# A change to a kernel

A Trainium2 kernel in raw Bass. Each change is traced through the code before it is run; then its result is given, and at the end why.

## The inputs

From the reference program:

~~~python
kernel_name = 'mk_decoder_postln_d1_seqx_r4_7f9eba'
~~~

The reference program's inputs, by name, type and shape:

~~~text
x: float32 [32, 112, 256]
ctx_1024: float32 [32, 375, 256]
mask_BxSxS2_ff0: float32 [32, 112, 375]
L0_attn_norm1_w: float32 [256]
L0_attn_in_proj_w: float32 [1064, 256]
L0_attn_conv_w: float32 [544, 1, 4]
L0_attn_conv_b: float32 [544]
L0_attn_A_param: float32 [8, 16]
L0_attn_dt_bias: float32 [8]
L0_attn_D_skip: float32 [8]
L0_attn_out_proj_w: float32 [256, 512]
L0_attn_out_proj_b: float32 [256]
L0_attn_norm2_w: float32 [256]
L0_attn_fc1_w: float32 [1024, 256]
L0_attn_fc1_b: float32 [1024]
L0_attn_fc2_w: float32 [256, 1024]
L0_attn_fc2_b: float32 [256]
L0_xattn_ln_g: float32 [256]
L0_xattn_ln_b: float32 [256]
L0_xattn_cln_g: float32 [256]
L0_xattn_cln_b: float32 [256]
L0_xattn_Wq: float32 [256, 1024]
L0_xattn_Wkv: float32 [256, 128]
L0_xattn_Wout: float32 [1024, 256]
L0_xattn_W1: float32 [256, 2048]
L0_xattn_W2: float32 [1024, 256]
L0_ffn_w1: float32 [1024, 256]
L0_ffn_b1: float32 [1024]
L0_ffn_w2: float32 [256, 1024]
L0_ffn_b2: float32 [256]
~~~

## The kernel

This version passes the check below. Parts that the changes do not touch are left out, as marked.

~~~python
from contextlib import ExitStack
import numpy as np
import concourse.bass as bass
from concourse import mybir
FP32 = mybir.dt.float32
INT32 = mybir.dt.int32
FP16 = mybir.dt.float16
FP8 = mybir.dt.float8e4
ALU = mybir.AluOpType
ACT = mybir.ActivationFunctionType
B, S, D = 32, 112, 256
J = 375
# ... lines 13 to 20 left out
Q = 16
# ... lines 22 to 25 left out
HA, DH = 16, 64
KA = HA * DH // 128
JT, JP = 3, 125
# ... lines 29 to 34 left out
    def __init__(self, sem, per, first=0, apart=None):
        self.sem, self.per, self.first, self.apart = sem, per, first, apart
    def value(self, i, k):
        return i * self.per + (k + self.first)
def hold(eng, count, i, k=0, apart=None):
    v = count.value(i, k)
    if isinstance(v, int) and v <= 0:
        return
    eng.wait_ge(count.sem, v)
    if apart is not None:
        eng.sem_inc(apart, 1)
# ... lines 46 to 58 left out
def mixer(nc, ctx0, ident, i_in, x_dram, xm_dram, w):
    ctx = ExitStack()
    with ctx:
        def sb(name, shape, dt=FP32):
            return ctx.enter_context(nc.sbuf_tensor(name, shape, dt))
# ... lines 64 to 167 left out
        def bank(n):
            return PS[:, n, :]
# ... lines 170 to 174 left out
        def _(sp):
# ... lines 176 to 181 left out
            sp.dma_start(ident[:, :], w["ident"]).then_inc(i_in, 16)
# ... lines 183 to 198 left out
        def _(pe):
            def turn_tokens(i):
                pe.wait_ge(a_nv.sem, a_nv.value(i, a_nv.per))
                hold(pe, a_cv, i - 1, 3 * 4)
                for k in range(KD):
                    for b in range(GB):
                        last = pe.transpose(bank(2 + k)[:, b * S:(b + 1) * S], xs[:, b, k * 128:(k + 1) * 128], ident[0:S, 0:S])
# ... lines 206 to 234 left out
            def spread_roots(i):
                pe.wait_ge(a_rr.sem, a_rr.value(i, a_rr.per))
                for c in range(2):
                    for b in range(GB):
                        last = pe.matmul(bank(4 + c)[:, b * S:(b + 1) * S], rr[:, 2 * GB + c * GB + b:2 * GB + c * GB + b + 1].to_broadcast([S, 128]),
                                         ident[0:S, 0:S], start=True, stop=True)
# ... lines 241 to 247 left out
            def turn_u(i):
                pe.wait_ge(a_si.sem, a_si.value(i, a_si.per))
                for b in range(GB):
                    if b >= 2:
                        hold(pe, a_uTc, i, b - 1)
                    for k in range(KI):
                        last = pe.transpose(bank(b % 2)[0:S, k * 128:(k + 1) * 128], ua[:, k, b * S:(b + 1) * S], ident[:, :])
                    last.then_inc(a_uT.sem, 1)
            def scan(i):
# ... lines 257 to 270 left out
                for b in range(GB):
                    if b == 1:
                        hold(pe, b_gl, i - 1, KH)
                    for half, blocks in enumerate((range(0, 4), range(4, NQ))):
                        if b >= 2:
                            pe.wait_ge(b_mc.sem, b_mc.value(i, 2 * (b - 2) + half + 1))
                        for j in blocks:
                            for c in range(2):
                                rows = (j + 1) * Q
                                last = pe.matmul(bank(2 * (b % 2) + half)[0:rows, (j % 4) * 128:(j % 4 + 1) * 128],
                                                 Rb[:, c, b, j * S:j * S + rows], Lm[:, c, b * NQ + j, :, :],
# ... lines 282 to 295 left out
            def turn_mixed(i):
                pe.wait_ge(b_nv.sem, b_nv.value(i, b_nv.per))
                for k in range(KD):
                    for b in range(GB):
                        last = pe.transpose(bank(6 + k)[:, b * S:(b + 1) * S], xs[:, b, k * 128:(k + 1) * 128], ident[0:S, 0:S])
# ... lines 301 to 359 left out
        def _(act):
# ... lines 361 to 370 left out
            def scaled_a(i):
# ... lines 372 to 377 left out
                for b in range(GB):
                    act.activation(xs[:, b, :], token(i, b), ACT.Copy, scale=rr[:, b:b + 1]).then_inc(a_nv.sem, 1)
            def normed_a(i):
                act.wait_ge(a_xt.sem, a_xt.value(i, 1))
                hold(act, a_proj, i - 1, NT)
                for k in range(KD):
                    act.activation(xa[:, k, :], bank(2 + k)[:, 0:T], ACT.Copy, scale=n1w[:, k:k + 1]).then_inc(a_xn.sem, 1)
# ... lines 385 to 422 left out
            def turned_u(i):
                hold(act, b_y, i - 1, GB)
                for b in range(GB):
                    act.wait_ge(a_uT.sem, a_uT.value(i, b + 1))
                    act.activation(uT[:, b, :], bank(b % 2)[0:S, :], ACT.Copy).then_inc(a_uTc.sem, 1)
            def heads(i, part):
# ... lines 429 to 431 left out
                for n in range(4 * part, 4 * part + 4):
                    c, h = divmod(n, HM)
                    act.activation(Lm[:, c, :, h, :], Lp[:, c, :].rearrange("p (k l) -> p k l", l=Q), ACT.Copy,
                                   scale=hmask[:, h:h + 1]).then_inc(a_Lm.sem, 1)
            def normed_b(i):
                act.wait_ge(b_xt.sem, b_xt.value(i, 1))
                hold(act, b_f1, i - 1, KH)
                for k in range(KD):
                    act.activation(xb[:, k, :], bank(6 + k)[:, 0:T], ACT.Copy, scale=n2w[:, k:k + 1]).then_inc(b_hn.sem, 1)
# ... lines 441 to 473 left out
            act.activation(w_out[:, :, :], w_out[:, :, :], ACT.Copy, scale=0.25).then_inc(s_prep.sem, 1)
# ... lines 475 to 665 left out
        def _(pool):
            def chain(i):
# ... lines 668 to 670 left out
                mid = slice(HALF - 1, HALF + 1)
# ... lines 672 to 678 left out
                for k in range(1, HALF):
                    lo, hi = HALF - 1 - k, HALF + k
                    new, old = slice(lo, hi + 1, 2 * k + 1), slice(lo + 1, hi, 2 * k - 1)
# ... lines 682 to 755 left out
ROWS = 128
NP = HA // 2 * S // ROWS
STEPS = GB * NP
U = 2 * STEPS
NB = (NP + 1) // 2
SLOT = 4
MISC = (6, 7, 5)
SEATS = len(MISC)
XB = 2
RESULT, TOKENS, FINAL = (10, 11, 12), (20, 21, 22), (25, 26, 27)
CLN = 3 * JT + 1 + RSQRT
GH = GB // 2
TH = GH * S
HLN = 3 * GH + 1 + RSQRT
def schedule():
    at = {(p, s): [] for p in range(STEPS) for s in "XY"}
    for c in range(KD):
        for n in range(4):
            at[4 * c + n + 1, "Y"].append(("out", c, n))
    for n, s in enumerate("XY"):
        at[9, s].append(("back", n))
    for f in range(KH):
        at[W1_AT + f, "X"].append(("gate", f))
        at[W1_AT + f, "Y"].append(("value", f))
    for n, s in enumerate("XY"):
        at[18, s].append(("ftoken", n))
        at[24, s].append(("token", n))
        at[25, s].append(("down", n))
    for n in range(KH):
        at[20 + n // 2, "XY"[n % 2]].append(("up", n))
    for b, places in ((1, ((3, "X"), (4, "X"), (5, "X"), (6, "X"))), (2, ((10, "X"), (11, "X"), (12, "X"), (13, "X"))),
                      (3, ((17, "X"), (18, "X"), (19, "X"), (20, "X"))), (0, ((24, "X"), (25, "X"), (26, "X"), (27, "X")))):
        for place, piece in zip(places, (("turned", b, 0), ("turned", b, 1), ("kv", b), ("vback", b))):
            at[place].insert(0, piece)
    at[STEPS - 1, "Y"] += [("query", n) for n in range(KA)]
    return at
# ... lines 792 to 806 left out
class Seats:
# ... lines 808 to 812 left out
        self.body, self.per = self.places(body)
        self.last, _ = self.places([x for x in body if x not in AHEAD])
        self.base = [n0[k] - self.per[k] for k in range(SEATS)]
    def places(self, order):
        n, at = [0] * SEATS, {}
        for x in order:
            k = seat(x[1:] if x[0] == "start" else x)
            at[x] = n[k]
            n[k] += 1
        return at, n
# ... lines 823 to 848 left out
def attention(nc, ctx0, apart, ident, xm_dram, ctx_dram, mask_dram, out_dram, w):
    ctx = ExitStack()
    with ctx:
        def sb(name, shape, dt=FP32):
            return ctx.enter_context(nc.sbuf_tensor(name, shape, dt))
        def count(name, per, first=0):
# ... lines 855 to 877 left out
        cx = sb("x_cx", [JP, 2, JT, D])
# ... lines 879 to 881 left out
        va = sb("x_va", [JP, 2, JT, DH])
        mk = sb("x_mk", [ROWS, SLOT, J])
        pr = sb("x_pr", [ROWS, 2 * SLOT, J])
        mx = sb("x_mx", [ROWS, 2 * SLOT])
        sums = sb("x_sum", [ROWS, 2 * SLOT])
        rc = sb("x_rc", [ROWS, 2 * SLOT])
        pT = sb("x_pT", [JP, 8, JT, ROWS])
# ... lines 889 to 896 left out
        PS = ctx.enter_context(nc.psum_tensor("x_ps", [128, 8, 512], FP32))
# ... lines 898 to 907 left out
        l_mk = [count(f"x_lmk{n}", 16 * STEPS // SLOT) for n in range(SLOT)]
# ... lines 909 to 919 left out
        h_n = count("h_n", U)
        h_t = count("h_t", U)
        h_c = count("h_c", U)
# ... lines 923 to 943 left out
        def bank(n):
            return PS[:, n, :]
# ... lines 946 to 961 left out
        def batch(p):
            return p // NP * NB + p % NP // 2
        def half(ap, h):
            return ap[..., h * TH:(h + 1) * TH]
        def pair_of(h):
            return slice(GH * h, GH * h + GH)
# ... lines 968 to 975 left out
        @block.sync
        def _(sp):
            def masks(i, p):
                b, r = divmod(p, NP)
                hold(sp, h_m, i, 2 * (p - SLOT) + 2)
                src = mask_dram[i * GB + b, Q * r:Q * r + ROWS, :]
                sp.dma_start(mk[:, p % SLOT, :], src).then_inc(l_mk[p % SLOT].sem, 16)
            def contexts(i, b):
                sp.dma_start(cx[:, b % 2, :, :], ctx_dram[i * GB + b, :, :].rearrange("(t p) d -> p t d", p=JP)).then_inc(l_cx[b % 2].sem, 16)
            def tokens_in(i):
                sp.dma_start(X[:, i % XB, :, :], xm_dram[i * GB:(i + 1) * GB, :, :].rearrange("b s d -> s b d")).then_inc(l_x[i % XB].sem, 16)
            def group(it, first=False, last=False):
                for p in range(STEPS):
                    if p == 12 and not first and not last:
                        sp.wait_ge(o_s.sem, o_s.value(it, 0))
                        tokens_in(it + 1)
                    if p + 3 < STEPS:
                        masks(it, p + 3)
                    elif not last:
                        masks(it + 1, p + 3 - STEPS)
                    if p == 6:
                        filled(sp, it, ("turned", 1, 1))
                        contexts(it, 3)
                    if p == 13 and not last:
                        filled(sp, it, ("turned", 2, 1))
                        contexts(it + 1, 0)
                    if p == 20 and not last:
                        filled(sp, it, ("turned", 3, 1))
                        contexts(it + 1, 1)
                    if p == 26 and not last:
                        filled(sp, it, ("turned", 0, 1))
                        contexts(it + 1, 2)
                if not first:
                    result(it - 1)
            def result(i):
                sp.wait_ge(f_ln.sem, f_ln.value(i, LN))
                sp.dma_start(out_dram[i * GB:(i + 1) * GB, :, :].rearrange("b s d -> s b d"), fs[:, :, :]).then_inc(f_out.sem, 16)
            tokens_in(0)
            for dst, src in ((cols[:, :], w["x_cols"]), (wq[:, :, :], w["x_wq"])):
                sp.dma_start(dst, src).then_inc(l_q.sem, 16)
            contexts(0, 0)
            sp.dma_start(wkv[:, :, :], w["x_wkv"]).then_inc(l_kv.sem, 16)
            for p in range(3):
                masks(0, p)
            for dst, src in ((fw2[:, :, :], w["f_w2"]), (fb2[:, :], w["f_b2"])):
                sp.dma_start(dst, src).then_inc(l_down.sem, 16)
            contexts(0, 1)
            sp.dma_start(w1[:, :, :], w["x_w1"]).then_inc(l_w1.sem, 16)
            tokens_in(1)
            filled(sp, -1, ("turned", 0, 1))
            contexts(0, 2)
            for dst, src in ((w2[:, :, :], w["x_w2"]), (wo[:, :, :], w["x_wo"])):
                sp.dma_start(dst, src).then_inc(l_w2.sem, 16)
            for dst, src in ((fw1[:, :, :], w["f_w1"]), (fb1[:, :], w["f_b1"])):
                sp.dma_start(dst, src).then_inc(l_up.sem, 16)
            group(0, first=True)
            for it in range(1, NG - 1):
                group(it)
            group(NG - 1, last=True)
            for h in range(2):
                b0 = (NG - 1) * GB + GH * h
                sp.wait_ge(t_fl.sem, t_fl.value(h, HLN))
                sp.dma_start(out_dram[b0:b0 + GH, :, :].rearrange("b s d -> s b d"), fs[:, pair_of(h), :]).then_inc(t_out.sem, 16)
            sp.wait_ge(f_out.sem, f_out.value(NG - 1, 0))
            sp.wait_ge(t_out.sem, t_out.value(2, 0))
        @block.gpsimd
        def _(pool):
            pool.wait_ge(l_w2.sem, 2 * 16)
            pool.tensor_scalar(w2[:, :, :], w2[:, :, :], 0.5, None, ALU.mult).then_inc(s_half.sem, 1)
        @block.tensor
        def _(pe):
            def scores(i, p):
                b, r = divmod(p, NP)
                if p == 0:
                    for n in (KA - 2, KA - 1):
                        emptied(pe, i - 1, ("query", n))
                if r == 0:
                    emptied(pe, made_in(i, b), ("kv", b))
                hold(pe, h_m, i, 2 * p)
                for e in range(2):
# ... lines 1056 to 1067 stand in the diff
                    return
                pe.wait_ge(h_c.sem, h_c.value(i, 2 * p + 2))
                if r == 1:
                    emptied(pe, made_in(i, b), ("vback", b))
                    hold(pe, o_c, i, 2 * b)
                if r == 5:
                    pe.wait_ge(o_c.sem, o_c.value(i, 2 * b + 1))
                at, n, k = (r // 2 % 2) * 2 * ROWS, r % 2 + 1, batch(p) % 2
                for t in range(JT):
                    for e in range(2):
                        last = pe.matmul(bank(4)[DH * e:DH * e + DH, at:at + n * ROWS], va[:, b % 2, t, :], pT[:, 4 * k + e:4 * k + 2 * n:2, t, :],
                                         start=(t == 0), stop=(t == JT - 1))
                last.then_inc(h_o.sem, 1)
            def out_part(it, c, n):
                if n == 0:
                    emptied(pe, it - 1, ("value", KH - 1))
                    to, _ = vacant(pe, it, ("out", c, 3))
                if c == 0 and n == 2:
                    pe.wait_ge(o_c.sem, o_c.value(it, 0))
                to = bank(MISC[2])
                for m in range(4 * n, 4 * n + 4):
                    k, at = m % KA, slice(c * 128, (c + 1) * 128)
                    lhs, rhs = (w2[:, k, at], ff[:, k, :]) if m < KH else (wo[:, k, at], OT[:, (it - 1) % 2, :, k * S:(k + 1) * S])
                    last = pe.matmul(to[:, 0:T], lhs, rhs, start=(m == 0), stop=(m == KA + KH - 1))
                if n == 3:
                    last.then_inc(full[2].sem, 1)
            def up_tile(it, piece, weights, at, moving):
                to, done = vacant(pe, it, piece)
                for k in range(KD):
                    last = pe.matmul(to[:, 0:T], weights[:, k, at:at + 128], moving[:, k, :], start=(k == 0), stop=(k == KD - 1))
                last.then_inc(done, 1)
            def tokens(it, piece, src):
                to, done = vacant(pe, it, piece)
                k = piece[-1]
                for b in range(GB):
                    last = pe.transpose(to[:, b * S:(b + 1) * S], src[:, b, k * 128:(k + 1) * 128], ident[0:S, 0:S])
                last.then_inc(done, 1)
            def part(it, piece):
                kind, n = piece[0], piece[-1]
                if kind == "out":
                    out_part(it, piece[1], n)
                elif kind == "back":
                    if n == 0:
                        for c in range(KD):
                            emptied(pe, it, ("out", c, 3))
                    to, done = vacant(pe, it, piece)
                    for b in (2 * n, 2 * n + 1):
                        for c in range(KD):
                            at = (b % 2) * D + c * 128
                            last = pe.transpose(to[0:S, at:at + 128], oT[:, c, b * S:(b + 1) * S], ident[:, :])
                    last.then_inc(done, 1)
                elif kind == "token":
                    if n == 0:
                        pe.wait_ge(x_ln.sem, x_ln.value(it + 1, LN))
                    tokens(it, piece, xs)
                elif kind == "query":
                    if n == 0:
                        for k in range(KD):
                            emptied(pe, it, ("token", k))
                    up_tile(it, piece, wq, n * 128, xn)
                elif kind == "gate":
                    up_tile(it, piece, w1, HID + n * 128, xn)
                elif kind == "value":
                    up_tile(it, piece, w1, n * 128, xn)
                elif kind == "ftoken":
                    if n == 0:
                        pe.wait_ge(o_ln.sem, o_ln.value(it - 1, LN))
                    tokens(it, piece, x2)
                elif kind == "up":
                    if n == 0:
                        for k in range(KD):
                            emptied(pe, it, ("ftoken", k))
                    up_tile(it, piece, fw1, n * 128, fxn)
                elif kind == "down":
                    if n == 0:
                        for m in (KH - 2, KH - 1):
                            emptied(pe, it, ("up", m))
                    to, done = vacant(pe, it, piece)
                    for b in range(2):
                        at = (2 * n + b) * S
                        for k in range(KH):
                            last = pe.matmul(to[0:S, b * D:(b + 1) * D], hq[:, k, at:at + S], fw2q[:, k, :], start=(k == 0), stop=(k == KH - 1))
                    last.then_inc(done, 1)
                elif kind == "turned":
# ... lines 1152 to 1155 left out
                    for t in range(JT):
                        last = pe.transpose(to[:, t * JP:(t + 1) * JP], cx[:, b % 2, t, n * 128:(n + 1) * 128], ident[0:JP, 0:JP])
# ... lines 1158 to 1165 left out
                elif kind == "vback":
                    pe.wait_ge(c_v.sem, c_v.value(held_by(it, n), n + 1))
                    to, done = vacant(pe, it, piece)
                    for t in range(JT):
                        last = pe.transpose(to[0:JP, t * DH:(t + 1) * DH], vT[DH:2 * DH, t * JP:(t + 1) * JP], ident[DH:2 * DH, DH:2 * DH])
# ... lines 1171 to 1182 left out
            def end_out(h, c, k0, k1):
# ... lines 1184 to 1193 left out
                for m in range(k0, k1):
                    k, at = m % KA, slice(c * 128, (c + 1) * 128)
                    lhs, rhs = (w2[:, k, at], half(ff[:, k, :], h)) if m < KH else (wo[:, k, at], OT[:, (NG - 1) % 2, pair_of(h), k * S:(k + 1) * S])
# ... lines 1197 to 1199 left out
            def end_back(h):
# ... lines 1201 to 1205 left out
                for b in range(GH):
                    for c in range(KD):
                        at = b * D + c * 128
                        last = pe.transpose(bank(6)[0:S, at:at + 128], oT[:, c, (GH * h + b) * S:(GH * h + b + 1) * S], ident[:, :])
                last.then_inc(t_bk.sem, 1)
            def end_turn(h):
                to = bank((6, 5)[h])
                pe.wait_ge(t_ln.sem, t_ln.value(h, HLN))
                for k in range(KD):
                    for b in range(GH):
                        at = k * TH + b * S
                        last = pe.transpose(to[:, at:at + S], x2[:, GH * h + b, k * 128:(k + 1) * 128], ident[0:S, 0:S])
                last.then_inc(t_ft.sem, 1)
            def end_up(h, n0, n1):
                if n0 == 0:
                    pe.wait_ge(t_fx.sem, t_fx.value(h, 1))
                for n in range(n0, n1):
                    if h == 0 and n == 0:
                        pe.wait_ge(h_m.sem, h_m.value(NG - 1, U))
                    if h == 0 and n == 2:
                        pe.wait_ge(h_c.sem, h_c.value(NG - 1, U))
                    if KH * h + n >= 4:
                        pe.wait_ge(t_hq.sem, t_hq.value(h, n - 3))
                    for k in range(KD):
                        last = pe.matmul(bank(n % 4)[:, 0:TH], fw1[:, k, n * 128:(n + 1) * 128], half(fxn[:, k, :], h), start=(k == 0), stop=(k == KD - 1))
                    last.then_inc(t_up.sem, 1)
            def end_down(h):
                pe.wait_ge(t_hq.sem, t_hq.value(h, KH))
                if h == 0:
                    pe.wait_ge(o_c.sem, o_c.value(NG, 0))
                for b in range(GH):
                    at = (GH * h + b) * S
                    for k in range(KH):
                        last = pe.matmul(bank((4, 7)[h])[0:S, b * D:(b + 1) * D], hq[:, k, at:at + S], fw2q[:, k, :], start=(k == 0), stop=(k == KH - 1))
                last.then_inc(t_dn.sem, 1)
            def early(p):
                if p == 23:
                    end_out(0, 0, 0, KH)
                elif p == 24:
                    end_out(0, 0, KH, KH + KA)
                    end_out(0, 1, 0, KH)
                elif p == 25:
                    end_out(0, 1, KH, KH + KA)
                elif p == 27:
                    end_back(0)
                    end_out(1, 0, 0, KH)
            def parts(it, p, slot, first, last):
                if first and p == W1_AT and slot == "X":
                    pe.wait_ge(l_w1.sem, 16)
                for piece in AT[p, slot]:
                    if not (first and piece in BEHIND) and not (last and piece in AHEAD):
                        part(it, piece)
            pe.wait_ge(l_q.sem, 2 * 16)
            for k in range(KD):
                part(-1, ("token", k))
            for n in range(KA):
                part(-1, ("query", n))
            pe.wait_ge(l_kv.sem, 16)
            for piece in (("turned", 0, 0), ("turned", 0, 1), ("kv", 0), ("vback", 0)):
                part(-1, piece)
            group(0, first=True)
            pe.wait_ge(l_w2.sem, 2 * 16)
            pe.wait_ge(s_half.sem, 1)
            pe.wait_ge(l_up.sem, 2 * 16)
            pe.wait_ge(s_q.sem, 2)
            for it in range(1, NG - 1):
                group(it)
            group(NG - 1, last=True)
            times_v(NG - 1, STEPS - 3)
            turn(NG - 1, STEPS - 2)
            end_out(1, 1, 0, KH)
            times_v(NG - 1, STEPS - 2)
            turn(NG - 1, STEPS - 1)
            times_v(NG - 1, STEPS - 1)
            end_turn(0)
            end_up(0, 0, 2)
            for c in range(KD):
                end_out(1, c, KH, KH + KA)
            end_back(1)
            end_up(0, 2, KH)
            end_down(0)
            end_turn(1)
            end_up(1, 0, KH)
            end_down(1)
# ... lines 1290 to 1301 stand in the diff
                    act.wait_ge(h_m.sem, h_m.value(i, 2 * p + e + 1))
                    act.activation(pr[:, k, :], pr[:, k, :], ACT.Exp, scale=-1.0, bias=mx[:, k:k + 1], accum_out=sums[:, k:k + 1]).then_inc(h_e.sem, 1)
            def heads_out(i, p):
                b, r = divmod(p, NP)
                if r == 3 and b == 0 and i >= 2:
                    filled(act, i - 1, ("out", KD - 1, 3))
                if r in (3, NP - 1):
                    at, n = (0, 4 * ROWS) if r == 3 else (4 * ROWS, (NP - 4) * ROWS)
                    act.wait_ge(h_o.sem, h_o.value(i, batch(p) + 1))
                    act.activation(OT[:, i % 2, b, at:at + n], bank(4)[:, 0:n], ACT.Copy).then_inc(o_c.sem, 1)
            def part(it, piece):
                kind, n = piece[0], piece[-1]
                if kind == "token":
                    src, done = filled(act, it, piece)
                    if it >= 0:
                        emptied(act, it, ("value", KH - 1))
                    act.activation(xn[:, n, :], src[:, 0:T], ACT.Identity, scale=ln_g[:, n:n + 1], bias=ln_b[:, n:n + 1]).then_inc(done, 1)
                elif kind == "query":
                    src, done = filled(act, it, piece)
                    if n == 0:
                        hold(act, h_s, it, U)
                    act.activation(qT[:, :, n * S:(n + 1) * S], src[:, 0:T].rearrange("p (b s) -> p b s", s=S), ACT.Copy,
                                   scale=float(DH) ** -0.5).then_inc(done, 1)
                elif kind == "gate":
                    src, _ = filled(act, it, piece)
                    if n >= 2:
                        emptied(act, it, ("gate", n - 2))
                    act.activation(th[:, n % 2, :], src[:, 0:T], ACT.Tanh, scale=0.5).then_inc(x_th.sem, 1)
                elif kind == "ftoken":
                    src, done = filled(act, it, piece)
                    act.activation(fxn[:, n, :], src[:, 0:T], ACT.Copy).then_inc(done, 1)
                elif kind == "up":
                    src, done = filled(act, it, piece)
                    if n == 0 and it > 1:
                        filled(act, it - 1, ("down", 1))
                    act.activation(hq[:, n, :], src[:, 0:T], ACT.Relu, bias=fb1[:, n:n + 1], saturate=False).then_inc(done, 1)
                elif kind == "turned":
                    b = piece[1]
                    src, done = filled(act, it, piece)
                    if n == 0 and it >= 0:
                        filled(act, it if b != 1 else it - 1, ("kv", (b - 1) % GB))
                    act.activation(cT[:, n, :], src[:, 0:J], ACT.Identity, scale=cg[:, n:n + 1], bias=cb[:, n:n + 1]).then_inc(done, 1)
                elif kind == "kv":
                    src, done = filled(act, it, piece)
                    hold(act, h_s, held_by(it, n), 2 * NP * (n - 1))
                    act.activation(kT[0:DH, n % 2, :], src[0:DH, 0:J], ACT.Copy)
                    act.wait_ge(c_v.sem, c_v.value(held_by(it, n), n + 1))
                    act.activation(kT[DH:2 * DH, n % 2, :], src[0:DH, 0:J], ACT.Copy).then_inc(done, 1)
                elif kind == "out" and n == 3:
                    src, done = filled(act, it, piece)
                    if piece[1] == 0 and it > 1:
                        filled(act, it - 1, ("back", 1))
                    act.activation(oT[:, piece[1], :], src[:, 0:T], ACT.Copy).then_inc(done, 1)
            def parts(it, p, slot, first, last):
                for piece in AT[p, slot]:
                    if not (first and piece in BEHIND) and not (last and piece in AHEAD):
                        part(it, piece)
            def group(it, first=False, last=False):
                for p in range(STEPS):
                    if p >= 3 or not first:
                        heads_out(*back(it, p, 3))
                    if p >= 2 or not first:
                        copies(*back(it, p, 2))
                    exps(it, p)
                    parts(it, p, "X", first, last)
                    parts(it, p, "Y", first, last)
                    if last and p >= STEPS - 2:
                        end_out(0, p - (STEPS - 2))
            def end_out(h, c):
                if h == 0 and c == 0:
                    filled(act, NG - 1, ("back", 1))
                act.wait_ge(t_o.sem, t_o.value(h, c + 1))
                act.activation(half(oT[:, c, :], h), end_bank(h, c), ACT.Copy).then_inc(t_oT.sem, 1)
            def end_turned(h):
                act.wait_ge(t_ft.sem, t_ft.value(h, 1))
                act.activation(half(fxn[:, :, :], h), bank((6, 5)[h])[:, 0:KD * TH].rearrange("p (k t) -> p k t", k=KD), ACT.Copy).then_inc(t_fx.sem, 1)
            def end_up(h, n0, n1):
                for n in range(n0, n1):
                    if h == 0 and n == 0:
                        filled(act, NG - 1, ("down", 1))
                    act.wait_ge(t_up.sem, t_up.value(h, n + 1))
                    act.activation(half(hq[:, n, :], h), bank(n % 4)[:, 0:TH], ACT.Relu, bias=fb1[:, n:n + 1], saturate=False).then_inc(t_hq.sem, 1)
            act.wait_ge(l_q.sem, 2 * 16)
            for piece in AHEAD:
                part(-1, piece)
            group(0, first=True)
            act.wait_ge(l_up.sem, 2 * 16)
            for it in range(1, NG - 1):
                group(it)
            group(NG - 1, last=True)
            for p in (STEPS - 2, STEPS - 1):
                heads_out(NG - 1, p - 1)
                copies(NG - 1, p)
            heads_out(NG - 1, STEPS - 1)
            end_turned(0)
            end_up(0, 0, 2)
            for c in range(KD):
                end_out(1, c)
            end_up(0, 2, KH)
            end_turned(1)
            end_up(1, 0, KH)
        @block.vector
        def _(dve):
            x_bn, c_bn, o_bn, f_bn = (bn[:, GB * n:GB * n + GB, :] for n in range(4))
            x_mv, c_mv, o_mv, f_mv = (mv[:, GB * n:GB * n + GB, :] for n in range(4))
            x_st, c_st, o_st, f_st = (st[:, 16 * n:16 * n + 12] for n in range(4))
            def highest(i, p):
                k = 2 * (p % SLOT)
                dve.wait_ge(l_mk[p % SLOT].sem, l_mk[p % SLOT].value(i, 16 * (p // SLOT + 1)))
# ... lines 1411 to 1417 stand in the diff
                k = 2 * (p % SLOT)
                dve.wait_ge(h_e.sem, h_e.value(i, 2 * p + 2))
                dve.reciprocal(rc[:, k:k + 2], sums[:, k:k + 2]).then_inc(h_r.sem, 1)
                dve.wait_ge(h_r.sem, h_r.value(i, p + 1))
                for e in range(2):
                    dve.tensor_scalar(pr[:, k + e, :], pr[:, k + e, :], rc[:, k + e:k + e + 1], None, ALU.mult).then_inc(h_n.sem, 1)
            def context_norm(it, b, stage):
                i, c = held_by(it, b), b % 2
                if stage == 0:
                    dve.wait_ge(l_cx[c].sem, l_cx[c].value(i, 16 * (b // 2 + 1)))
                    norm_stats(dve, i, lambda t: cx[:, c, t, :], c_bn[0:JP], c_mv[0:JP], c_ln, JT, CLN * b)
                elif stage == 1:
                    norm_root(dve, i, c_mv[0:JP], c_st[0:JP], c_ln, JT, CLN * b)
                else:
                    norm_apply(dve, lambda t: cx[:, c, t, :], lambda t: cx[:, c, t, :], c_mv[0:JP], c_st[0:JP], c_ln, JT)
            def tokens_norm(it, stage):
                i = it + 1
                if stage == 0:
                    dve.wait_ge(l_x[i % XB].sem, l_x[i % XB].value(i // XB + 1, 0))
                    norm_stats(dve, i, lambda b: token(X, i, b), x_bn[0:S], x_mv[0:S], x_ln, GB)
                elif stage == 1:
                    norm_root(dve, i, x_mv[0:S], x_st[0:S], x_ln, GB)
                else:
                    if it >= 0:
                        filled(dve, it - 1, ("token", 1))
                    norm_apply(dve, lambda b: token(X, i, b), lambda b: xs[:, b, :], x_mv[0:S], x_st[0:S], x_ln, GB)
            def result_norm(i, stage):
                if stage == 0:
                    norm_stats(dve, i, lambda b: so[:, b, :], o_bn[0:S], o_mv[0:S], o_ln, GB, ready=lambda b: dve.wait_ge(o_s.sem, o_s.value(i, b // 2 + 1)))
                elif stage == 1:
                    norm_root(dve, i, o_mv[0:S], o_st[0:S], o_ln, GB)
                else:
                    hold(dve, f_s, i, 0)
                    norm_apply(dve, lambda b: so[:, b, :], lambda b: x2[:, b, :], o_mv[0:S], o_st[0:S], o_ln, GB)
            def final_norm(i, stage):
                if stage == 0:
                    norm_stats(dve, i, lambda b: fs[:, b, :], f_bn[0:S], f_mv[0:S], f_ln, GB, ready=lambda b: dve.wait_ge(f_s.sem, f_s.value(i, b // 2 + 1)))
                elif stage == 1:
                    norm_root(dve, i, f_mv[0:S], f_st[0:S], f_ln, GB)
                else:
                    norm_apply(dve, lambda b: fs[:, b, :], lambda b: fs[:, b, :], f_mv[0:S], f_st[0:S], f_ln, GB)
            def part(it, piece):
                kind, n = piece[0], piece[-1]
                if kind == "gate":
                    dve.wait_ge(x_th.sem, x_th.value(it, n + 1))
                    src, done = filled(dve, it, piece)
                    if n == 0 and it >= 1:
                        filled(dve, it, ("out", KD - 1, 3))
                    dve.scalar_tensor_tensor(out=ff[:, n, :], in0=th[:, n % 2, :], scalar=1.0, in1=src[:, 0:T], op0=ALU.add, op1=ALU.mult).then_inc(done, 1)
                elif kind == "value":
                    src, done = filled(dve, it, piece)
                    emptied(dve, it, ("gate", n))
                    dve.tensor_tensor(ff[:, n, :], ff[:, n, :], src[:, 0:T], ALU.mult).then_inc(done, 1)
                elif kind == "kv":
                    src, _ = filled(dve, it, piece)
                    if it >= 0:
                        filled(dve, it if n != 1 else it - 1, ("vback", (n - 1) % GB))
                    dve.tensor_copy(vT[DH:2 * DH, :], src[DH:2 * DH, 0:J]).then_inc(c_v.sem, 1)
                elif kind == "vback":
                    src, done = filled(dve, it, piece)
                    hold(dve, h_o, held_by(it, n), NB * (n - 1))
                    dve.tensor_copy(va[:, n % 2, :, :], src[0:JP, 0:JT * DH].rearrange("p (t d) -> p t d", d=DH)).then_inc(done, 1)
                elif kind == "back":
                    i = it - 1
                    src, done = filled(dve, it, piece)
                    dve.tensor_tensor(so[:, 2 * n:2 * n + 2, :], src[0:S, :].rearrange("p (b d) -> p b d", d=D), X[:, i % XB, 2 * n:2 * n + 2, :], ALU.add).then_inc(done, 1)
                    emptied(dve, it, piece)
                    dve.sem_inc(o_s.sem, 1)
                elif kind == "down":
                    i = it - 1
                    src, done = filled(dve, it, piece)
                    o = oq[:, 2 * n:2 * n + 2, :]
                    dve.tensor_tensor(o, src[0:S, :].rearrange("p (b d) -> p b d", d=D), fb2q[:, :].unsqueeze(1).to_broadcast([S, 2, D]), ALU.add).then_inc(done, 1)
                    emptied(dve, it, piece)
                    if n == 0:
                        hold(dve, f_out, i)
                    dve.tensor_tensor(fs[:, 2 * n:2 * n + 2, :], o, x2[:, 2 * n:2 * n + 2, :], ALU.add).then_inc(f_s.sem, 1)
            def end_back(h):
                dve.wait_ge(t_bk.sem, t_bk.value(h, 1))
                dve.tensor_tensor(so[:, pair_of(h), :], bank(6)[0:S, :].rearrange("p (b d) -> p b d", d=D), X[:, (NG - 1) % XB, pair_of(h), :], ALU.add).then_inc(t_so.sem, 1)
# ... lines 1498 to 1524 left out
            def group(it, first=False, last=False):
                for p in range(STEPS):
# ... lines 1527 to 1529 left out
                    b, r = divmod(p, NP)
# ... lines 1531 to 1567 left out
def program(nc, x, ctx_dram, mask_dram, w, out):
    xm = nc.dram_tensor("x_mixed", (B, S, D), FP32, kind="Internal").ap()
    with ExitStack() as ctx:
        ident = ctx.enter_context(nc.sbuf_tensor("ident", [128, 128], FP32))
        i_in = ctx.enter_context(nc.semaphore("i_in"))
        apart = ctx.enter_context(nc.semaphore("waits_apart"))
        mixer(nc, ctx, ident, i_in, x, xm, w)
        attention(nc, ctx, apart, ident, xm, ctx_dram, mask_dram, out, w)
def lay_out(inp):
# ... lines 1577 to 1582 left out
    def rows(a):
# ... lines 1584 to 1603 left out
    out["bo"] = rows(f["L0_attn_out_proj_b"])
    out["fc1"] = ktiles(f["L0_attn_fc1_w"].T)
    out["fc2"] = ktiles(f["L0_attn_fc2_w"].T)
    out["bf2"] = rows(f["L0_attn_fc2_b"])
    out["ident"] = np.eye(128, dtype=np.float32)
# ... lines 1609 to 1618 left out
    out["f_b2"] = rows(f["L0_ffn_b2"])
# ... lines 1620 to 1636 left out
~~~

## The check

Each version is built for the chip and then run in the instruction-level simulator with its race detector on. The run must end, and the outputs must be finite and agree with the reference within bounds. A version can fail by a data race, a semaphore race, a deadlock, NaN or inf, wrong values, a read of memory that it has not written, or a refusal by the build. The simulator fills memory that was never written with NaN and refuses most reads of bytes that still belong to an earlier tile.

## Change 1, to the kernel above

~~~diff
--- before.py
+++ after.py
@@ -1056,12 +1056,15 @@
                     rows = slice(DH * e, DH * e + DH)
                     pe.matmul(bank(e)[:, 0:J], qT[rows, b, r * ROWS:(r + 1) * ROWS], kT[rows, b % 2, :], start=True, stop=True).then_inc(h_s.sem, 1)
             def turn(i, p):
-                for e in range(2):
-                    pe.wait_ge(h_n.sem, h_n.value(i, 2 * p + e + 1))
-                    hold(pe, h_c, i, 2 * p + e - 1)
+                pe.wait_ge(h_n.sem, h_n.value(i, 2 * p + 2))
+                hold(pe, h_c, i, 2 * p)
+                for k in range(2):
                     for t in range(JT):
-                        last = pe.transpose(bank(2 + e)[0:JP, t * ROWS:(t + 1) * ROWS], pr[:, 2 * (p % SLOT) + e, t * JP:(t + 1) * JP], ident[:, :])
-                    last.then_inc(h_t.sem, 1)
+                        for g in range(2):
+                            rows, at = slice(64 * g, 64 * g + 64), (k * JT + t) * 64
+                            last = pe.transpose(bank(2 + g)[0:JP, at:at + 64], pr[rows, 2 * (p % SLOT) + k, t * JP:(t + 1) * JP], ident[rows, rows])
+                            if k == 1 and t == JT - 1:
+                                last.then_inc(h_t.sem, 1)
             def times_v(i, p):
                 b, r = divmod(p, NP)
                 if r % 2 == 0 and r < NP - 1:
@@ -1290,12 +1293,13 @@
         @block.scalar
         def _(act):
             def copies(i, p):
-                for e in range(2):
-                    u = 2 * p + e
-                    act.wait_ge(h_t.sem, h_t.value(i, u + 1))
-                    if e == 0 and p % NP % 2 == 0:
+                k = 4 * (batch(p) % 2) + 2 * (p % NP % 2)
+                for g in range(2):
+                    act.wait_ge(h_t.sem, h_t.value(i, 2 * p + g + 1))
+                    if g == 0 and p % NP % 2 == 0:
                         hold(act, h_o, i, batch(p) - 1)
-                    act.activation(pT[:, 4 * (batch(p) % 2) + 2 * (p % NP % 2) + e, :, :].rearrange("p t s -> p (t s)"), bank(2 + e)[0:JP, 0:JT * ROWS], ACT.Copy).then_inc(h_c.sem, 1)
+                    act.activation(pT[:, k:k + 2, :, 64 * g:64 * g + 64].rearrange("p e t s -> p (e t) s"),
+                                   bank(2 + g)[0:JP, 0:2 * JT * 64].rearrange("p (x s) -> p x s", s=64), ACT.Copy).then_inc(h_c.sem, 1)
             def exps(i, p):
                 for e in range(2):
                     k = 2 * (p % SLOT) + e
@@ -1411,7 +1415,8 @@
                 for e in range(2):
                     u = 2 * p + e
                     dve.wait_ge(h_s.sem, h_s.value(i, u + 1))
-                    hold(dve, h_t, i, u + 1 - 2 * SLOT)
+                    if e == 0:
+                        hold(dve, h_t, i, 2 * (p - SLOT) + 2)
                     dve.tensor_tensor_reduce(pr[:, k + e, :], bank(e)[:, 0:J], mk[:, p % SLOT, :], -1.0, 3.0e38, ALU.add, ALU.min,
                                              mx[:, k + e:k + e + 1]).then_inc(h_m.sem, 1)
             def divide(i, p):
~~~

### Trace

1. Hunks in order.
   - `turn`: the wait becomes `h_n` at 2p+2 and the hold `h_c` at 2p, both taken once. The six 128-row transposes become twelve 64-row ones, rows 0-63 into bank 2 and rows 64-127 into bank 3, with two increments of `h_t`.
   - `copies`: the loop runs over row halves g. It reads 384 columns of bank 2+g, writes `pT[:, k:k+2, :, 64g:64g+64]`, and increments `h_c` once per half.
   - `highest`: the hold on `h_t` is taken once, at e == 0, with value 2(p-4)+2.

2. Shapes in `turn`. `pr` is [128, 8, 375], JP is 125 and JT is 3. For g=1, k=0, t=0 the source is `pr[64:128, 2*(p%4), 0:125]`, the identity is `ident[64:128, 64:128]`, and the output is `bank(3)[0:125, 0:64]`. The transpose of [64,125] is [125,64], which fits. The last offset is (1*3+2)*64 = 320, ending at 384, inside 512 fp32 columns. `ident[rows, rows]` is a diagonal block of `np.eye(128)`, so it is a 64x64 identity. Source and identity both start at partition 64 and the output at 0, so the array tile sits at row 64, column 0. The Trainium skill, on TensorE, gives 0/32/64/96 as valid positions that must match the operands' start partitions. All tensors here are fp32, so the two-slot rule for narrow transposes does not apply. Legal.

3. Do row tiles share a bank? Consecutive transposes alternate g, so rows 0-63 and rows 64-127 can overlap in the array. The Trainium skill's PSUM page says two row tiles must not write one bank × quadrant at once. Here `bank(2 + g)` ties each row half to its own bank: all six g=0 writes go to bank 2 and all six g=1 writes to bank 3. Neighbours on PE: `scores` writes banks 0 and 1, `times_v` writes bank 4, and the pieces write `MISC` banks 6, 7, 5. None of them is bank 2 or 3. The tail's `end_up` does write banks 2 and 3, but waits `h_c` at U before n == 2, hence after the last copy and therefore after the last transposes. No collision among PE writes.

4. Are pieces in one bank lost through a cleared written-bit? Each transpose writes its own 64 columns and nothing accumulates into them; clearing bits leaves data intact. The six pieces cover columns 0..383 exactly once, on partitions 0..124, and `copies` reads `[0:JP, 0:384]`. Every byte read has been written in the same trip.

5. Counts on `h_t`. Per p the inner statement increments at k=1, t=2 for g=0 and again for g=1: two per pair, U = 2*STEPS per group, matching `count("h_t", U)`.
   - First trip, p=0, i=0: the values are 1 then 2.
   - Middle, p=13: 27 then 28.
   - Last, p=27 (16 heads, NP = 7, STEPS 28 with GB 4): 55 then 56 = U, and the next group starts at 56.

   `copies` waits 2p+g+1, so g=0 passes at 2p+1. Could the g=1 increment arrive first? They come from adjacent matmuls in different row groups; the skill states that MATMULs start and complete in program order, tiled ones included. So value 2p+1 means g=0's last transpose, and all five earlier bank-2 ones, have finished. Bank 3 may still be receiving its final piece while ACT reads bank 2, but that is a different bank.

6. Reuse of banks 2 and 3. `turn(p)` now holds `h_c` at 2p. `copies(p-1)` raises it to 2(p-1)+2 = 2p, so both halves have been read before the first new write. For p=0, i=0 the hold's value is 0 and is skipped, with no reader yet. At p=0, i=1 it is 56, the completion of group 0's copies. The old two-part hold was 2p-1 and 2p; the new one is the stricter, needed because bank 3 is written by the second transpose.

7. Source readiness. Both k columns are read, and for either g. `divide` increments `h_n` once per e, after each `tensor_scalar`, so 2p+2 means both `pr[:, k]` and `pr[:, k+1]` are normalised. Waiting on e=0 alone would be wrong for k=1, but the value used covers it.

8. Reuse of `pr`. `highest(p)` overwrites slots 2*(p%4)+e, last read by `turn(p-4)`. Each slot is read by both g, so its final reader can be the last g=1 transpose. The hold at e=0 asks 2(p-4)+2, the second increment of that turn. For p=4 this is 2, for p=27 it is 48, and for p=0 in group 1 it is 56-6 = 50, which is turn(24) of group 0: 2*24+2 = 50. With e=1 no longer waiting, DVE issues it after the wait at e=0, so it is covered. The `exps` and `divide` writes to the same slots follow `h_m` and `h_e`, downstream of `highest`.

9. The copy's layout. `k = 4*(batch(p)%2) + 2*(p%NP%2)` is the old index without e. In `pT` [125, 8, 3, 128] the slice has strides 384 for e (count 2), 128 for t (count 3), and 1 for s (64). Since 3*128 = 384, `(e t)` merges to one step of 128, count 6. The source view has x = e*3+t with step 64. So `pT[j, k+e, t, 64g+s]` receives `pr[64g+s, slot+e, t*125+j]`, the same content as before. Both sides are [125, 6, 64], partitions from 0, and all fp32. Elementwise order agrees.

10. Reuse and reading of `pT`. Half g=0 takes `hold(act, h_o, i, batch(p) - 1)` at even r; g=1 and the odd-r pair follow on the same ACT queue, so their writes start after that wait. At p=6, r=6, batch 3: hold 2 frees the slot of batch 1. `times_v` waits `h_c` at 2p+2, both halves, before `pT[:, 4*k + e:4*k + 2*n:2, t, :]` reads all 128 columns. A pair at even r below NP - 1 returns early and is read only at the following odd r, whose higher `h_c` value includes it.

11. Deadlock? `turn(p)` needs `divide(p)` and `copies(p-1)`. `copies(p-1)` needs `turn(p-1)` and an older `h_o`. `highest(p)` needs `turn(p-4)` complete, where before its e=0 half needed the same turn's first increment and its e=1 half the second. The body of PE's `group` is left out. The tail shows `times_v(27-2)`, `turn(26)`, then `times_v(26)`, `turn(27)`, so turns lag scores by about two pairs, short of four. No new edge points to a later pair.

12. Weighing. No fault was found. The riskiest new access is the pair of concurrently running row tiles in `turn`, whose banks are separated by `bank(2 + g)`; the early bank-2 read by ACT rests on in-order matmul completion. The left-out `group` lines are a small residual, as is the builder's handling of the merged `(e t)` view. The forecast is a pass.

Verdict before the run: it passes the check (chance of passing: 90 in 100).

### Result

The version passed the check. It also gave the right result on a Trainium2 chip.

## Why change 1 passed

A near version failed with a data race:

~~~text
PsumBankConflict: PSUM bank conflict (core 0): PE WRITE(x_ps) and the earlier PE WRITE(x_ps) both use PSUM bank 2, partitions 0-31, and nothing orders them: the earlier instruction is PE instruction #1822 and engine PE is only synchronized with PE instructions through #1815. PSUM collision: two Tensor Engine matmuls from different row tiles (stationary operands at SBUF partitions 0 and 64, tiling mode 64x128) write the same PSUM bank quadrant (partitions 0-124 and 0-124) without ordering. The PE array runs different row tiles of one tiling mode concurrently; on trn2 this is NRT error 1004 (PSUM_COLLISION) at 4 or more fp32 columns per matmul and silently wrong sums at 1-2 columns.
[cut]
~~~

From that version to this one (the hunks that bear on the fault; one other is left out):

~~~diff
--- before.py
+++ after.py
@@ -1059,11 +1059,10 @@
                 pe.wait_ge(h_n.sem, h_n.value(i, 2 * p + 2))
                 hold(pe, h_c, i, 2 * p)
-                for d in range(2):
+                for k in range(2):
                     for t in range(JT):
-                        for e in range(2):
-                            g = (e + d) % 2
-                            rows, at = slice(64 * g, 64 * g + 64), t * ROWS + 64 * g
-                            last = pe.transpose(bank(2 + e)[0:JP, at:at + 64], pr[rows, 2 * (p % SLOT) + e, t * JP:(t + 1) * JP], ident[rows, rows])
-                            if d == 1 and t == JT - 1:
+                        for g in range(2):
+                            rows, at = slice(64 * g, 64 * g + 64), (k * JT + t) * 64
+                            last = pe.transpose(bank(2 + g)[0:JP, at:at + 64], pr[rows, 2 * (p % SLOT) + k, t * JP:(t + 1) * JP], ident[rows, rows])
+                            if k == 1 and t == JT - 1:
                                 last.then_inc(h_t.sem, 1)
             def times_v(i, p):
@@ -1295,10 +1294,11 @@
         def _(act):
             def copies(i, p):
-                for e in range(2):
-                    u = 2 * p + e
-                    act.wait_ge(h_t.sem, h_t.value(i, u + 1))
-                    if e == 0 and p % NP % 2 == 0:
+                k = 4 * (batch(p) % 2) + 2 * (p % NP % 2)
+                for g in range(2):
+                    act.wait_ge(h_t.sem, h_t.value(i, 2 * p + g + 1))
+                    if g == 0 and p % NP % 2 == 0:
                         hold(act, h_o, i, batch(p) - 1)
-                    act.activation(pT[:, 4 * (batch(p) % 2) + 2 * (p % NP % 2) + e, :, :].rearrange("p t s -> p (t s)"), bank(2 + e)[0:JP, 0:JT * ROWS], ACT.Copy).then_inc(h_c.sem, 1)
+                    act.activation(pT[:, k:k + 2, :, 64 * g:64 * g + 64].rearrange("p e t s -> p (e t) s"),
+                                   bank(2 + g)[0:JP, 0:2 * JT * 64].rearrange("p (x s) -> p x s", s=64), ACT.Copy).then_inc(h_c.sem, 1)
             def exps(i, p):
                 for e in range(2):
~~~

The place most likely to break is `turn`, where 64-row transposes from stationary rows 0-63 and 64-127 alternate with no wait between them. The Trainium skill's PSUM page states the deciding rule: different row tiles must not write one bank at the same time, and software must see to it. The message says the same for trn2.

`last = pe.transpose(bank(2 + g)[0:JP, at:at + 64], ...)` meets the rule, because the row half g chooses the bank. All six g=0 writes land in bank 2 and all six g=1 writes in bank 3, each at its own 64 columns, since `at` is `(k * JT + t) * 64`.

The near version wrote `bank(2 + e)` with `g = (e + d) % 2`. Bank 2 (e=0) then took rows 0-63 in pass d=0 and rows 64-127 in pass d=1. That is the reported pair: stationary partitions 0 and 64, bank 2, partitions 0-124, disjoint columns but the same quadrants. Which d and t instruction #1822 is, the message does not say.

Since each bank now holds one row half of both heads, `copies` writes `pT[:, k:k + 2, :, 64 * g:64 * g + 64]`, which puts the columns back.

The trace in hindsight. The forecast was right. Step 3 decided it: `bank(2 + g)` keeps each row tile in its own bank, the very property the near version lacked.

The counts hold on recounting: `h_t` 55 and 56 at p=27, hold `h_c` 2p in `turn`, offsets ending at 384 of 512 columns, and 2·24+2 = 50 for group 1's first reuse of `pr`.

Step 11 rested on the left-out body of PE's `group`, inferring the lag from the tail. Step 3's claim about all PE writes also leaned on `end_bank`, which is not printed. The pass settles both for the simulator, along with the build's acceptance of the merged `(e t)` view; the chip run gave the right result.

To carry over. When a transpose or matmul is split into row halves issued without a wait between them, list for each PSUM bank the stationary start partitions that write it. Disjoint columns do not separate two row tiles; separate banks do.
